# A change to a kernel

A Trainium2 kernel in raw Bass. Each change is traced through the code before it is run; then its result is given, and at the end why.

## The kernel

This version passes the check below. Parts that the changes do not touch are left out, as marked.

~~~python
import concourse.bass as bass
from concourse import mybir
from contextlib import ExitStack
FP32 = mybir.dt.float32
INT32 = mybir.dt.int32
UINT32 = mybir.dt.uint32
ALU = mybir.AluOpType
ACT = mybir.ActivationFunctionType
AX = mybir.AxisListType
P = 128
B, T, H = 64, 128, 128
G = 4
NG = B // G
GW = G * T
# ... lines 15 to 21 left out
HP = 32
HC = P // HP
NC = HEADS // HC
E2, F2 = 8, 512
C2 = F2 // P
E3, F3 = 32, 32
# ... lines 28 to 31 left out
STEPS = 8
def pipelined(eng, n, parts):
    depth = max(lag for lag, _ in parts)
    first = depth + 2 + depth % 2
    def one(j):
        for lag, emit in parts:
            if 0 <= j - lag < n:
                emit(j - lag, (j - lag) % 2, (j - lag) // 2)
    for j in range(first):
        one(j)
    with eng.Fori(first // 2, n // 2) as half:
        for u in range(2):
            for lag, emit in parts:
# ... lines 45 to 50 stand in the diff
    eng.wait_ge(sem, (i - (lag - 1)) * per)
def program(nc, a, out):
    ctx = ExitStack()
    with ctx:
        def sb(name, shape, dt=FP32):
            return ctx.enter_context(nc.sbuf_tensor(name, shape, dt))
# ... lines 57 to 60 left out
        def lb(name, shape, dt=FP32):
            return layers[0].enter_context(nc.sbuf_tensor(name, shape, dt))
        held = []
# ... lines 64 to 68 left out
        def sems(phase, names):
            release()
            held.extend(nc.alloc_semaphore(name=f"{phase}_{n}") for n in names.split())
            return type("Signals", (), dict(zip(names.split(), held)))
        X = sb("X", [P, B * H])
        AT = sb("AT", [P, B * T])
        FEAT = sb("FEAT", [P, B * T])
        AUX = sb("AUX", [P, B * T + B])
        EXP = sb("EXP", [P, 6144])
        BANKS = ctx.enter_context(nc.psum_tensor("BANKS", [P, 8, 512], FP32))
        PS = [BANKS[:, k, :] for k in range(8)]
        ident = sb("ident", [P, P])
        ones = sb("ones", [P, P])
        iota8 = sb("iota8", [P, 8])
# ... lines 83 to 85 left out
        STATS = sb("STATS", [P, 2, G, 6])
        MV = sb("MV", [P, 2, G, 2])
        RS = sb("RS", [P, 2, 5, G])
        STATSB = sb("STATSB", [P, 2, G, 6])
        MVB = sb("MVB", [P, 2, G, 2])
        RSB = sb("RSB", [P, 2, 2, G])
        WA = sb("WA", [P, 2, GW])
        WB = sb("WB", [P, 2, GW])
        WC = sb("WC", [P, 2, GW])
        WD = sb("WD", [P, 2, GW])
# ... lines 96 to 101 stand in the diff
        def tile(t, k):
            return t[:, k * T:(k + 1) * T]
        weights = {}
        w_shapes = dict(rel=(H, H), root=(H, H), g0=(H, 1), be0=(H, 1), b0=(H, 1))
        def weight(name, shape, src, eng, sem):
            weights[name] = lb("w_" + name, shape)
            eng.dma_start(weights[name][:], src).then_inc(sem, 16)
        def column(v):
            return v.rearrange("(p a) -> p a", a=1)
        setup = type("Signals", (), {n: ctx.enter_context(nc.semaphore("setup_" + n)) for n in ("zero", "const", "load")})
        def wait_apart(eng, sem, value):
            value = value if isinstance(value, int) else eng.to_reg(value)
            eng.wait_ge(setup.const, 1)
            eng.wait_ge(sem, value)
        def statistics(v, i, par, stats, mv, s_raw, s_mv):
# ... lines 117 to 123 left out
        def inverse_deviation(pool, i, par, mv, rs, s_mv, s_var, s_rstd):
            pool.wait_ge(s_mv, i + 1)
            pool.tensor_tensor(rs[:, par, 0, :], mv[:, par, :, 1], epsilon[:], ALU.add).then_inc(s_var, 1)
            pool.wait_ge(s_var, i + 1)
            pool.tensor_tensor(rs[:, par, 1, :], rs[:, par, 0, :], mhalf[:], ALU.pow).then_inc(s_rstd, 1)
        def normalise(v, i, par, dst, mv, rs, row, s_done):
# ... lines 130 to 133 left out
        def transpose4(pe, ps, src, s_done):
            for k in range(G):
                last = pe.transpose(tile(ps, k), tile(src, k), ident[:])
            last.then_inc(s_done, 1)
        s = setup
        load0 = s.load
        with nc.Block() as block:
            @block.gpsimd
            def _(pool):
# ... lines 143 to 148 left out
                pool.affine_select(out=ident[:], in_=ident[:], compare_op=ALU.not_equal, fill=1.0, base=0,
                                   pattern=[[-1, P]], channel_multiplier=1).then_inc(s.const, 1)
# ... lines 151 to 176 left out
                def stats(i, par, half):
                    wait_apart(v, (s.in0, s.in1)[par], 32 * half + 32)
                    statistics(v, i, par, STATS, MV, s.raw, s.mv)
# ... lines 180 to 243 left out
                def xT(i, par, half):
                    pe.wait_ge(s.xn2, i + 1)
                    reused(pe, s.xT, i, 1)
                    transpose4(pe, PS[5], WE[:, par], s.x_ps)
# ... lines 248 to 266 left out
                def xT(i, par, half):
                    act.wait_ge(s.x_ps, i + 1)
                    dst = FEAT_v[:, G * i:G * i + G, :] if isinstance(i, int) else FEAT_v[:, bass.ds(i * G, G), :]
                    act.copy(dst, PS[5].rearrange("p (b t) -> p b t", b=G)).then_inc(s.xT, 1)
# ... lines 271 to 294 left out
            def _(pool):
                pool.memset(HS[:, 0:B], 0.0).then_inc(s.zero, 1)
                pool.memset(cell[:, 1, :], 0.0).then_inc(s.zero, 1)
# ... lines 298 to 385 left out
                def load(i, par, half):
                    reused(sp, s.adjT_ps, i, 2)
                    sp.dma_start(STAGE[:, par].rearrange("p (b j) -> p b j", b=G),
                                 dgroup(adj_v, i)).then_inc((s.in0, s.in1)[par], 16)
# ... lines 390 to 396 left out
                def dev(i, par, half):
                    inverse_deviation(pool, i, par, MV, RS, s.mv, s.var, s.rstd)
# ... lines 399 to 420 left out
                def norm(i, par, half):
                    v.wait_ge(s.rstd, i + 1)
                    reused(v, s.x_ps, i, 2)
                    normalise(v, i, par, WA, MV, RS, 1, s.xn)
# ... lines 425 to 446 left out
                def xT(i, par, half):
                    pe.wait_ge(s.xn, i + 1)
                    reused(pe, s.xT, i, 1)
                    transpose4(pe, PS[2], WA[:, par], s.x_ps)
# ... lines 451 to 481 left out
                def xT(i, par, half):
                    act.wait_ge(s.x_ps, i + 1)
                    reused(act, s.conv, i, 2)
                    act.copy(WB[:, par], PS[2]).then_inc(s.xT, 1)
# ... lines 486 to 515 left out
        scratch = nc.dram_tensor("scratch_b2", (B, H), FP32, kind="Internal").ap()
# ... lines 517 to 695 left out
                def norm(i, par, half):
                    reused(v, s.xb, i, 2)
                    v.tensor_scalar(XN1[:, par, 0:H], cols(X, i, H), cols(MEAN4, i, 1), cols(RSTD4, i, 1),
                                    ALU.subtract, ALU.mult).then_inc(s.xn, 1)
# ... lines 700 to 744 left out
                def dev(i, par, half):
                    inverse_deviation(pool, i, par, MV, RS, s.mv, s.var, s.rstd)
# ... lines 747 to 756 left out
                def stats(i, par, half):
                    statistics(v, i, par, STATS, MV, s.raw, s.mv)
                def norm(i, par, half):
                    v.wait_ge(s.rstd, i + 1)
                    reused(v, s.x_ps, i, 2)
                    normalise(v, i, par, WA, MV, RS, 1, s.xn)
# ... lines 763 to 767 left out
                def xT(i, par, half):
                    pe.wait_ge(s.xn, i + 1)
                    reused(pe, s.xT, i, 1)
                    transpose4(pe, PS[0], WA[:, par], s.x_ps)
# ... lines 772 to 797 left out
        NEGMAX = lb("NEGMAX", [P, 2, HEADS])
        with nc.Block() as block:
# ... lines 800 to 809 left out
            def _(pe):
# ... lines 811 to 837 left out
                def product(i, par, half):
                    pe.wait_ge(s.vp, i + 1)
                    reused(pe, s.ot, i, 1)
                    for k in range(NC):
                        pe.wait_ge(s.pTa, 2 * i + k + 1)
                        for what in range(2):
                            for n in range(HC):
                                h = HC * (n % 2) + 2 * k + n // 2
                                lhsT = ones[:, 0:HP] if what else VP[:, par, h, :]
                                at = (2 * what + k) * T
# ... lines 848 to 861 left out
            def _(act):
# ... lines 863 to 866 left out
                def exps(i, par, half):
                    reused(act, s.pT, i, 2, 2)
                    for k in range(2):
                        act.wait_ge(s.top, 2 * i + k + 1)
                        for n in range(4):
                            j, c = 2 * k + n // 2, n % 2
                            last = act.activation(tile(EXS[:, par], 4 * k + n), tile(PS[j], c), ACT.Exp,
                                                  bias=NEGMAX[:, par, 4 * k + n:4 * k + n + 1])
# ... lines 875 to 877 left out
            def _(v):
# ... lines 879 to 885 left out
                def weigh(i, par, half):
                    reused(v, s.pv, i, 2)
                    for k in range(2):
                        v.wait_ge(s.pT, 2 * i + k + 1)
                        adj = cols(AT, i, T).unsqueeze(1).to_broadcast([P, 4, T])
                        v.scalar_tensor_tensor(PTA[:, par, 4 * k * T:4 * (k + 1) * T].rearrange("p (n t) -> p n t", n=4),
                                               adj, ADJ_EPS, PS[4 + k].rearrange("p (n t) -> p n t", n=4),
                                               ALU.add, ALU.mult).then_inc(s.pTa, 1)
                def divide(i, par, half):
                    v.wait_ge(s.pv, i + 1)
                    v.reciprocal(INV[:, par, 0:NC * T], PS[7][:, NC * T:2 * NC * T]).then_inc(s.inv, 1)
                    v.wait_ge(s.inv, i + 1)
                    reused(v, s.y, i, 2)
                    v.tensor_tensor(OT[:, par, 0:NC * T], PS[7][:, 0:NC * T], INV[:, par, 0:NC * T], ALU.mult).then_inc(s.ot, 1)
                def add(i, par, half):
                    v.wait_ge(s.y, i + 1)
# ... lines 902 to 978 stand in the diff
                    for k in range(G):
# ... lines 980 to 1102 stand in the diff
        b3g = lb("b3g", [H, 1])
        rw3 = lb("rw3", [H, E3])
        rb3 = lb("rb3", [P, E3])
        iota32 = lb("iota32", [P, E3])
        LG3 = lb("LG3", [P, 2, G, E3])
        TOP3 = lb("TOP3", [P, 2, G, 8])
# ... lines 1109 to 1114 left out
        with nc.Block() as block:
            @block.sync
            def _(sp):
                sp.dma_start(w3[:], a["L3_gnn_weight"]).then_inc(s.w, 16)
                sp.dma_start(b3g[:], column(a["L3_gnn_bias"])).then_inc(s.w, 16)
                sp.dma_start(rw3[:], a["L3_ffn_router_w_T"]).then_inc(s.w, 16)
                sp.dma_start(rb3[:], a["L3_ffn_router_b"].partition_broadcast(P)).then_inc(s.w, 16)
                sp.dma_start(b2_3[:], a["L3_ffn_b2"]).then_inc(s.w, 16)
            @block.gpsimd
# ... lines 1124 to 1129 stand in the diff
                    inverse_deviation(pool, i, par, MVB, RSB, s.mv2, s.var2, s.rstd2)
# ... lines 1131 to 1137 stand in the diff
                    pe.wait_ge(s.xn, i + 1)
                    reused(pe, s.xT, i, 1)
                    transpose4(pe, PS[0], WA[:, par], s.x_ps)
                def support(i, par, half):
                    pe.wait_ge(s.xT, i + 1)
                    reused(pe, s.sw, i, 1)
# ... lines 1144 to 1161 left out
                def logits(i, par, half):
# ... lines 1163 to 1167 left out
                def hot(i, par, half):
# ... lines 1169 to 1177 left out
            def _(act):
                def xT(i, par, half):
                    act.wait_ge(s.x_ps, i + 1)
                    reused(act, s.sw_ps, i, 2)
                    act.copy(WB[:, par], PS[0]).then_inc(s.xT, 1)
                def support(i, par, half):
                    act.wait_ge(s.sw_ps, i + 1)
                    reused(act, s.conv, i, 2)
                    act.copy(WC2[:, par], PS[1]).then_inc(s.sw, 1)
                def relu(i, par, half):
                    act.wait_ge(s.conv, i + 1)
                    reused(act, s.back, i, 2)
                    act.activation(WD[:, par], PS[2], ACT.Relu, bias=b3g[:]).then_inc(s.relu, 1)
                def feat(i, par, half):
                    act.wait_ge(s.f_ps, i + 1)
                    reused(act, s.keep, i, 2)
                    reused(act, s.lg_ps, i, 2)
                    act.copy(WF[:, par], PS[4]).then_inc(s.f, 1)
                def hot(i, par, half):
                    act.wait_ge(s.hT_ps, i + 1)
                    act.copy(cols(HOT_T, i), PS[6][0:E3, :]).then_inc(s.hot_T, 1)
                act.wait_ge(s.w, 5 * 16)
# ... lines 1200 to 1205 stand in the diff
                    v.wait_ge(s.rstd, i + 1)
                    reused(v, s.x_ps, i, 2)
                    normalise(v, i, par, WA, MV, RS, 1, s.xn)
                def add(i, par, half):
                    v.wait_ge(s.back, i + 1)
                    v.tensor_tensor(cols(X, i), cols(X, i), PS[3], ALU.add).then_inc(s.x1, 1)
                    wait_apart(v, s.x1, i + 1)
                    statistics(v, i, par, STATSB, MVB, s.raw2, s.mv2)
                def norm2(i, par, half):
# ... lines 1215 to 1217 left out
                def top(i, par, half):
                    v.wait_ge(s.lg_ps, i + 1)
                    v.tensor_tensor(LG3[:, par], PS[5][:, 0:G * E3].rearrange("p (g e) -> p g e", g=G),
                                    rb3[:].unsqueeze(1).to_broadcast([P, G, E3]), ALU.add).then_inc(s.lg, 1)
# ... lines 1222 to 1228 left out
                    last.then_inc(s.idx, 1)
                    v.wait_ge(s.idx, i + 1)
                    v.tensor_copy(IDXG3[:, par], IDX3[:, par]).then_inc(s.idf, 1)
                    v.wait_ge(s.idf, i + 1)
# ... lines 1233 to 1235 left out
                    last.then_inc(s.hot, 1)
                v.wait_ge(s.w, 5 * 16)
                v.tensor_scalar(dw[:], w3[:], SPARSITY, None, ALU.is_gt).then_inc(s.pos, 1)
                v.tensor_scalar(dwn[:], w3[:], -SPARSITY, None, ALU.is_lt).then_inc(s.neg, 1)
                v.wait_ge(s.neg, 1)
                v.wait_ge(s.pos, 1)
                v.tensor_tensor(w3[:], dw[:], dwn[:], ALU.subtract).then_inc(s.dw, 1)
# ... lines 1243 to 1249 stand in the diff
        W2_3 = EXP[:, HID:2 * HID].rearrange("p (c d) -> p c d", c=C3)
        GATE = EXP[0:E3, 2 * HID:3 * HID]
        H3 = EXP[:, 3 * HID:3 * HID + 4 * GW].rearrange("p (a n) -> p a n", a=4)
        with nc.Block() as block:
            @block.sync
            def _(sp):
# ... lines 1256 to 1258 left out
                sp.dma_start(GATE, a["L3_ffn_b1"].rearrange("e f -> (e f)").partition_broadcast(E3)).then_inc(s.gb, 16)
            @block.gpsimd
            def _(pool):
                pool.wait_ge(s.gb, 16)
                pool.affine_select(out=GATE, in_=GATE, compare_op=ALU.is_ge, fill=NONE, base=0, pattern=[[1, HID]],
                                   channel_multiplier=-F3).then_inc(s.g1, 1)
                pool.wait_ge(s.g1, 1)
                pool.affine_select(out=GATE, in_=GATE, compare_op=ALU.is_ge, fill=NONE, base=F3 - 1, pattern=[[-1, HID]],
                                   channel_multiplier=F3).then_inc(s.g2, 1)
            @block.tensor
            def _(pe):
                def up(i, c):
# ... lines 1271 to 1275 left out
                def down(i, c, par):
# ... lines 1277 to 1301 left out
            def _(act):
# ... lines 1303 to 1312 left out
                def result(i, par):
                    act.wait_ge(s.hid, (i + 1) * C3)
                    reused(act, s.back, i, 2)
                    act.activation(WD[:, par], PS[4 + par], ACT.Relu).then_inc(s.y, 1)
# ... lines 1317 to 1320 left out
            def _(v):
                def add(i, par, half):
                    v.wait_ge(s.back, i + 1)
                    v.tensor_tensor(cols(X, i), cols(X, i), PS[6], ALU.add).then_inc(s.x1, 1)
                pipelined(v, NG, [(0, add)])
# ... lines 1326 to 1336 left out
def kernel(**inputs):
# ... lines 1338 to 1342 left out
    for name, value in inputs.items():
        v = np.ascontiguousarray(value)
        arrays["in_" + name] = v
        aps[name] = nc.dram_tensor("in_" + name, v.shape, mybir.dt.from_np(v.dtype), kind="ExternalInput").ap()
    b1 = np.ascontiguousarray(np.asarray(inputs["L1_ffn_b1"]).reshape(E1 * C1, P).T)
    arrays["in_L1_ffn_b1_T"] = b1
    aps["L1_ffn_b1_T"] = nc.dram_tensor("in_L1_ffn_b1_T", b1.shape, FP32, kind="ExternalInput").ap()
    for name in ("Wq", "Wk", "Wv", "Wo"):
# ... lines 1351 to 1357 stand in the diff
    out = nc.dram_tensor("out_x", (B, T, H), FP32, kind="ExternalOutput").ap()
    program(nc, aps, out)
    return run_bass_kernel_spmd(nc, [arrays], core_ids=[0]).results[0]["out_x"]
~~~

## The check

Each version is built for the chip and then run in the instruction-level simulator with its race detector on. The run must end, and the outputs must be finite and agree with the reference within bounds. A version can fail by a data race, a semaphore race, a deadlock, NaN or inf, wrong values, a read of memory that it has not written, or a refusal by the build. The simulator fills memory that was never written with NaN and refuses most reads of bytes that still belong to an earlier tile.

## Change 1, to the kernel above

~~~diff
--- before.py
+++ after.py
@@ -45,6 +45,14 @@
                 emit(2 * half + (u - lag), (u - lag) % 2, half + (u - lag) // 2)
     for j in range(n, n + depth):
         one(j)
+def in_turn(n, parts):
+    depth = max(lag for lag, _ in parts)
+    for j in range(n + depth):
+        for lag, emit in parts:
+            if 0 <= j - lag < n:
+                emit(j - lag)
+def unrolled(n, parts):
+    in_turn(n, [(lag, lambda i, emit=emit: emit(i, i % 2, i // 2)) for lag, emit in parts])
 def reused(eng, sem, i, lag, per=1):
     if isinstance(i, int) and i < lag:
         return
@@ -96,6 +104,8 @@
         WC2 = sb("WC2", [P, 2, GW])
         WF = sb("WF", [P, 2, GW])
         WE = sb("WE", [P, 2, GW])
+        GATES = sb("GATES", [P, 2, B])
+        POS = sb("POS", [P, 2, B], INT32)
         def cols(t, i, w=GW, at=0, n=None):
             n = w if n is None else n
             return t[:, i * w + at:i * w + at + n] if isinstance(i, int) else t[:, bass.ds(i * w + at, n)]
@@ -902,77 +912,148 @@
                     v.tensor_tensor(cols(X, i, H), cols(X, i, H), PS[4][:, 0:H], ALU.add).then_inc(s.x1, 1)
                 pipelined(v, B, [(1, tops), (2, weigh), (2, divide), (3, add)])
         layer()
-        s = sems("rt2", "w one raw mv var rstd xn x_ps xT keep lg_ps lg top idx idf d th w2 w1 m1 mask")
-        NE = E2 + 1
+        s = sems("rt2", "w blank ctab raw mv var rstd xn x_ps xT lg_ps lg top idx idf d th w2 oh m ms car rk rb pp pf pos sent "
+                        "h_ps gelu y add")
         wr2 = lb("wr2", [H, E2])
-        MASK = lb("MASK", [P, B, NE])
         LG = lb("LG", [P, 2, G, E2])
         TOP = lb("TOP", [P, 2, G, 8])
         IDX = lb("IDX", [P, 2, G, 8], UINT32)
-        IDXG = lb("IDXG", [P, 2, G, 8])
-        TH = lb("TH", [P, 2, 4, G])
-        M1 = lb("M1", [P, 2, 2, G, E2])
-        b1_2 = lb("b1_2", [P, NE * C2])
-        b2_2 = lb("b2_2", [NE, H])
+        IDXG = lb("IDXG", [P, 2, G, 2])
+        TH = lb("TH", [P, 2, 2, G])
+        OH = lb("OH", [P, NG, G, 2, E2])
+        PFA = lb("PFA", [P, NG, G, 2])
+        MR = lb("MR", [P, 4, G, E2])
+        MS = lb("MS", [P, E2])
+        CAR = lb("CAR", [P, 4, E2])
+        RB = lb("RB", [P, G, E2])
+        PP = lb("PP", [P, G, 2, E2])
+        EBASE = lb("EBASE", [P, G, E2])
+        UPPER = lb("UPPER", [P, P])
+        b1_2 = lb("b1_2", [P, C2])
+        B1P = lb("B1P", [E2, F2])
+        B2BC = lb("B2BC", [P, E2, H])
+        B2SH = lb("B2SH", [P, H])
         W1_2 = AUX[:, 0:E2 * F2].rearrange("p (e f) -> p e f", e=E2)
         W2_2 = AUX[:, E2 * F2:2 * E2 * F2].rearrange("p (c d) -> p c d", d=H)
         W1_sh, W2_sh = WC[:, 0], WC[:, 1].rearrange("p (c d) -> p c d", d=H)
+        HSH = EXP[:, 0:2 * C2 * GW].rearrange("p (a n) -> p a n", a=2)
+        CAP2 = B * T + P
+        NONE2 = lb("NONE2", [P, H])
+        ROWS2 = E2 * CAP2 + E2 * P
+        sent2 = nc.dram_tensor("scratch_sent2", (ROWS2, H), FP32, kind="Internal").ap()
+        NT2 = 2 * B * T // P + E2
+        made2 = nc.dram_tensor("scratch_made2", (NT2 * P, H), FP32, kind="Internal").ap()
+        load_sh = ctx.enter_context(nc.semaphore("load_sh"))
         load_e2 = ctx.enter_context(nc.semaphore("load_e2"))
         with nc.Block() as block:
             @block.sync
             def _(sp):
                 sp.dma_start(wr2[:], a["L2_ffn_Wr"]).then_inc(s.w, 16)
-                sp.dma_start(W1_sh, a["L2_ffn_W1s"]).then_inc(load_e2, 16)
-                sp.dma_start(W2_sh, a["L2_ffn_W2s"].rearrange("(c p) d -> p c d", p=P)).then_inc(load_e2, 16)
+                sp.dma_start(W1_sh, a["L2_ffn_W1s"]).then_inc(load_sh, 16)
+                sp.dma_start(W2_sh, a["L2_ffn_W2s"].rearrange("(c p) d -> p c d", p=P)).then_inc(load_sh, 16)
+                sp.dma_start(b1_2[:], a["L2_ffn_b1s_T"]).then_inc(load_sh, 16)
                 sp.dma_start(W1_2, a["L2_ffn_W1p"].rearrange("e d f -> d e f")).then_inc(load_e2, 16)
                 sp.dma_start(W2_2, a["L2_ffn_W2p"].rearrange("e (c p) d -> p (e c) d", p=P)).then_inc(load_e2, 16)
-                sp.dma_start(b1_2[:, 0:E2 * C2], a["L2_ffn_b1p_T"]).then_inc(load_e2, 16)
-                sp.dma_start(b1_2[:, E2 * C2:], a["L2_ffn_b1s_T"]).then_inc(load_e2, 16)
-                sp.dma_start(b2_2[0:E2, :], a["L2_ffn_b2p"]).then_inc(load_e2, 16)
-                sp.dma_start(b2_2[E2:NE, :], a["L2_ffn_b2s"].rearrange("(o h) -> o h", o=1)).then_inc(load_e2, 16)
+                sp.dma_start(B1P[:], a["L2_ffn_b1p"]).then_inc(load_e2, 16)
+                sp.dma_start(B2BC[:].rearrange("p e d -> p (e d)"),
+                             a["L2_ffn_b2p"].rearrange("e d -> (e d)").partition_broadcast(P)).then_inc(load_e2, 16)
+                sp.dma_start(B2SH[:], a["L2_ffn_b2s"].partition_broadcast(P)).then_inc(load_e2, 16)
+                sp.wait_ge(s.ctab, 2)
+                for k in range(E2):
+                    sp.dma_start(sent2[E2 * CAP2 + k * P:E2 * CAP2 + (k + 1) * P, :], NONE2[:]).then_inc(s.blank, 16)
+                sp.wait_ge(s.blank, E2 * 16)
             @block.gpsimd
             def _(pool):
-                pool.memset(MASK[:, :, E2:NE], 1.0).then_inc(s.one, 1)
-                def dev(i, par, half):
-                    inverse_deviation(pool, i, par, MV, RS, s.mv, s.var, s.rstd)
-                def keep(i, par, half):
-                    pool.wait_ge(s.xT, i + 1)
-                    pool.tensor_copy(cols(FEAT, i), WB[:, par]).then_inc(s.keep, 1)
-                pipelined(pool, NG, [(0, dev), (2, keep)])
+                pool.iota(EBASE[:], [[0, G], [CAP2, E2]], base=0, channel_multiplier=0, allow_small_or_imprecise_dtypes=True)
+                pool.memset(NONE2[:], 0.0)
+                pool.memset(CAR[:, 0, :], 0.0).then_inc(s.ctab, 1)
+                pool.affine_select(out=UPPER[:], in_=ones[:], compare_op=ALU.is_gt, fill=0.0, base=0,
+                                   pattern=[[1, P]], channel_multiplier=-1).then_inc(s.ctab, 1)
+                def dev(i):
+                    inverse_deviation(pool, i, i % 2, MV, RS, s.mv, s.var, s.rstd)
+                def send(i):
+                    pool.wait_ge(s.pos, i + 1)
+                    for k in range(G):
+                        b = G * i + k
+                        for n in range(2):
+                            pool.indirect_dma_start(out=sent2, out_offset=bass.IndirectOffsetOnAxis(ap=POS[:, n, b:b + 1], axis=0),
+                                                    in_=cols(FEAT, b, H), in_offset=None).then_inc(s.sent, 16)
+                in_turn(NG, [(0, dev), (7, send)])
+                pool.wait_ge(s.sent, 2 * B * 16)
             @block.tensor
             def _(pe):
-                def xT(i, par, half):
+                def xT(i):
                     pe.wait_ge(s.xn, i + 1)
                     reused(pe, s.xT, i, 1)
-                    transpose4(pe, PS[0], WA[:, par], s.x_ps)
-                def logits(i, par, half):
+                    transpose4(pe, PS[0], cols(FEAT, i), s.x_ps)
+                def logits(i):
                     pe.wait_ge(s.xT, i + 1)
                     reused(pe, s.lg, i, 1)
                     for k in range(G):
-                        last = pe.matmul(PS[1][:, k * E2:(k + 1) * E2], tile(WB[:, par], k), wr2[:], start=True, stop=True)
+                        last = pe.matmul(PS[1][:, k * E2:(k + 1) * E2], tile(WB[:, i % 2], k), wr2[:], start=True, stop=True)
                     last.then_inc(s.lg_ps, 1)
+                def up(i):
+                    if i == 0:
+                        pe.wait_ge(load_sh, 3 * 16)
+                    for c in range(C2):
+                        u = i * C2 + c
+                        reused(pe, s.gelu, u, 2)
+                        pe.matmul(PS[2 + c % 2], W1_sh[:, c * P:(c + 1) * P], WB[:, i % 2], start=True, stop=True
+                                  ).then_inc(s.h_ps, 1)
+                def down(i):
+                    pe.wait_ge(s.gelu, (i + 1) * C2)
+                    reused(pe, s.add, i, 2)
+                    for k in range(G):
+                        for c in range(C2):
+                            last = pe.matmul(tile(PS[4 + i % 2], k), HSH[:, i % 2, c * GW + k * T:c * GW + (k + 1) * T],
+                                             W2_sh[:, c, :], start=(c == 0), stop=(c == C2 - 1))
+                    last.then_inc(s.y, 1)
+                def rank(i):
+                    pe.wait_ge(s.m, i + 1)
+                    if i:
+                        pe.wait_ge(s.car, i)
+                        pe.wait_ge(s.rb, i)
+                    dst = PS[6][:, 0:G * E2]
+                    pe.matmul(dst, UPPER[:], MR[:, i % 4].rearrange("p g e -> p (g e)"), start=True, stop=False, skip_group_check=True)
+                    for k in range(G - 1):
+                        rest = MR[:, i % 4, k, :].unsqueeze(1).to_broadcast([P, G - 1 - k, E2])
+                        pe.matmul(PS[6][:, (k + 1) * E2:G * E2].rearrange("p (g e) -> p g e", e=E2), ones[:], rest,
+                                  start=False, stop=False, skip_group_check=True)
+                    before = CAR[:, i % 4, :].unsqueeze(1).to_broadcast([P, G, E2])
+                    pe.matmul(dst.rearrange("p (g e) -> p g e", e=E2), ones[:], before,
+                              start=False, stop=True, skip_group_check=True).then_inc(s.rk, 1)
                 pe.wait_ge(s.w, 16)
-                pipelined(pe, NG, [(2, logits), (1, xT)])
+                pe.wait_ge(s.ctab, 2)
+                in_turn(NG, [(1, xT), (2, logits), (2, up), (5, rank), (3, down)])
             @block.scalar
             def _(act):
-                def xT(i, par, half):
+                def xT(i):
                     act.wait_ge(s.x_ps, i + 1)
-                    reused(act, s.keep, i, 2)
+                    reused(act, s.h_ps, i, 2, C2)
                     reused(act, s.lg_ps, i, 2)
-                    act.copy(WB[:, par], PS[0]).then_inc(s.xT, 1)
-                def th(i, par, half):
+                    act.copy(WB[:, i % 2], PS[0]).then_inc(s.xT, 1)
+                def gelu(i):
+                    if i == 0:
+                        act.wait_ge(load_sh, 3 * 16)
+                    reused(act, s.y, i, 2)
+                    for c in range(C2):
+                        act.wait_ge(s.h_ps, i * C2 + c + 1)
+                        act.activation(HSH[:, i % 2, c * GW:(c + 1) * GW], PS[2 + c % 2], ACT.Gelu,
+                                       bias=b1_2[:, c:c + 1]).then_inc(s.gelu, 1)
+                def th(i):
                     act.wait_ge(s.d, i + 1)
-                    act.activation(TH[:, par, 1, :], TH[:, par, 0, :], ACT.Tanh, scale=0.5).then_inc(s.th, 1)
-                pipelined(act, NG, [(3, th), (1, xT)])
+                    act.activation(TH[:, i % 2, 1, :], TH[:, i % 2, 0, :], ACT.Tanh, scale=0.5).then_inc(s.th, 1)
+                in_turn(NG, [(1, xT), (3, th), (2, gelu)])
             @block.vector
             def _(v):
-                def stats(i, par, half):
-                    statistics(v, i, par, STATS, MV, s.raw, s.mv)
-                def norm(i, par, half):
+                def stats(i):
+                    statistics(v, i, i % 2, STATS, MV, s.raw, s.mv)
+                def norm(i):
                     v.wait_ge(s.rstd, i + 1)
-                    reused(v, s.x_ps, i, 2)
-                    normalise(v, i, par, WA, MV, RS, 1, s.xn)
-                def top(i, par, half):
+                    normalise(v, i, 0, cols(FEAT, i).rearrange("p (o n) -> p o n", o=1), MV[:, i % 2:i % 2 + 1],
+                              RS[:, i % 2:i % 2 + 1], 1, s.xn)
+                def top(i):
+                    par = i % 2
                     v.wait_ge(s.lg_ps, i + 1)
                     v.tensor_copy(LG[:, par].rearrange("p g e -> p (g e)"), PS[1][:, 0:G * E2]).then_inc(s.lg, 1)
                     wait_apart(v, s.lg, i + 1)
@@ -980,123 +1061,221 @@
                         last = v.max(TOP[:, par, k, :], LG[:, par, k, :])
                     last.then_inc(s.top, 1)
                     wait_apart(v, s.top, i + 1)
+                    reused(v, s.th, i, 2)
+                    v.tensor_tensor(TH[:, par, 0, :], TOP[:, par, :, 1], TOP[:, par, :, 0], ALU.subtract).then_inc(s.d, 1)
                     for k in range(G):
                         last = v.max_index(IDX[:, par, k, :], TOP[:, par, k, :], LG[:, par, k, :])
                     last.then_inc(s.idx, 1)
-                    v.tensor_tensor(TH[:, par, 0, :], TOP[:, par, :, 1], TOP[:, par, :, 0], ALU.subtract).then_inc(s.d, 1)
+                def choice(i):
+                    par, ring = i % 2, i % 4
                     v.wait_ge(s.idx, i + 1)
-                    v.tensor_copy(IDXG[:, par], IDX[:, par]).then_inc(s.idf, 1)
-                def masks(i, par, half):
+                    v.tensor_copy(IDXG[:, par], IDX[:, par, :, 0:2]).then_inc(s.idf, 1)
                     v.wait_ge(s.th, i + 1)
-                    v.tensor_scalar(TH[:, par, 2, :], TH[:, par, 1, :], -0.5, 0.5, ALU.mult, ALU.add).then_inc(s.w1, 1)
-                    v.tensor_scalar(TH[:, par, 3, :], TH[:, par, 1, :], 0.5, 0.5, ALU.mult, ALU.add).then_inc(s.w2, 1)
+                    v.tensor_scalar(GATES[:, 0, G * i:G * i + G], TH[:, par, 1, :], -0.5, 0.5, ALU.mult, ALU.add)
+                    v.tensor_scalar(GATES[:, 1, G * i:G * i + G], TH[:, par, 1, :], 0.5, 0.5, ALU.mult, ALU.add).then_inc(s.w2, 1)
                     v.wait_ge(s.idf, i + 1)
-                    v.wait_ge(s.w2, i + 1)
-                    for n in range(2):
-                        for k in range(G):
-                            last = v.tensor_scalar(M1[:, par, n, k, :], iota8[:], IDXG[:, par, k, n:n + 1],
-                                                   TH[:, par, 2 + n, k:k + 1], ALU.is_equal, ALU.mult)
-                    last.then_inc(s.m1, 1)
-                    v.wait_ge(s.m1, i + 1)
-                    dst = MASK[:, G * i:G * i + G, 0:E2] if isinstance(i, int) else MASK[:, bass.ds(i * G, G), 0:E2]
-                    v.tensor_tensor(dst, M1[:, par, 0], M1[:, par, 1], ALU.add).then_inc(s.mask, 1)
-                pipelined(v, NG, [(1, norm), (0, stats), (2, top), (3, masks)])
-        s = sems("ex2", "mg mT_ps mT h_ps gelu y acc")
-        ORDER = [E2] + list(range(E2))
-        HB2 = EXP[:].rearrange("p (a n) -> p a n", a=3)
-        MG, MT = WD[:, 0, 0:G * NE], WE[0:NE, 0, 0:GW]
-        w1_of = lambda e: W1_sh if e == E2 else W1_2[:, e, :]
-        w2_of = lambda e, c: W2_sh[:, c, :] if e == E2 else W2_2[:, e * C2 + c, :]
-        def units(eng, part, tail=None):
-            for n in range(NE):
-                part(0, n, n)
-            with eng.Fori(1, NG) as g:
-                for n in range(NE):
-                    part(g, n, g * NE + n)
-            if tail:
-                tail()
+                    v.tensor_tensor(OH[:, i], iota8[:].unsqueeze(1).unsqueeze(1).to_broadcast([P, G, 2, E2]),
+                                    IDXG[:, par].unsqueeze(3).to_broadcast([P, G, 2, E2]), ALU.is_equal).then_inc(s.oh, 1)
+                    v.wait_ge(s.oh, i + 1)
+                    reused(v, s.rk, i, 3)
+                    v.tensor_tensor(MR[:, ring], OH[:, i, :, 0, :], OH[:, i, :, 1, :], ALU.add).then_inc(s.m, 1)
+                    v.wait_ge(s.m, i + 1)
+                    v.reduce_sum(MS[:], MR[:, ring].rearrange("p g e -> p e g"), AX.X).then_inc(s.ms, 1)
+                    v.wait_ge(s.ms, i + 1)
+                    v.tensor_tensor(CAR[:, (i + 1) % 4, :], CAR[:, ring, :], MS[:], ALU.add).then_inc(s.car, 1)
+                def place(i):
+                    v.wait_ge(s.rk, i + 1)
+                    v.tensor_tensor(RB[:].rearrange("p g e -> p (g e)"), PS[6][:, 0:G * E2],
+                                    EBASE[:].rearrange("p g e -> p (g e)"), ALU.add).then_inc(s.rb, 1)
+                    v.wait_ge(s.rb, i + 1)
+                    v.tensor_tensor(PP[:], OH[:, i], RB[:].unsqueeze(2).to_broadcast([P, G, 2, E2]), ALU.mult).then_inc(s.pp, 1)
+                    v.wait_ge(s.pp, i + 1)
+                    v.reduce_sum(PFA[:, i], PP[:], AX.X).then_inc(s.pf, 1)
+                    v.wait_ge(s.pf, i + 1)
+                    v.tensor_copy(POS[:, :, G * i:G * i + G].rearrange("p n g -> p g n"), PFA[:, i]).then_inc(s.pos, 1)
+                def add(i):
+                    v.wait_ge(s.y, i + 1)
+                    v.tensor_tensor(cols(X, i), cols(X, i), PS[4 + i % 2], ALU.add).then_inc(s.add, 1)
+                v.wait_ge(s.ctab, 2)
+                in_turn(NG, [(1, norm), (0, stats), (3, top), (6, place), (4, choice), (4, add)])
+        s = sems("ex2", "tot sh zr blank w1 b0 ai bi nt tri cu ge sel prp prv dd row ex oneh bb bt b2 tab in0 in1 in2 in3 in4 in5 t_ps xT h_ps "
+                        "gelu y_ps y out0 out1 out2 out3")
+        R_IN, R_OUT, R_H = 6, 4, 3
+        s_in = (s.in0, s.in1, s.in2, s.in3, s.in4, s.in5)
+        s_out = (s.out0, s.out1, s.out2, s.out3)
+        room = lambda at, n: EXP[:, at:at + n]
+        XI = FEAT[:, 0:R_IN * H].rearrange("p (a n) -> p a n", a=R_IN)
+        XTI = FEAT[:, 1024:1024 + 3 * P].rearrange("p (a n) -> p a n", a=3)
+        YO = FEAT[:, 2048:2048 + R_OUT * H].rearrange("p (a n) -> p a n", a=R_OUT)
+        HR = FEAT[:, 4096:4096 + R_H * F2].rearrange("p (a n) -> p a n", a=R_H)
+        W1R = FEAT[:, 6144:6144 + 3 * F2].rearrange("p (a n) -> p a n", a=3)
+        GE = room(0, NT2 * E2).rearrange("p (t e) -> p t e", e=E2)
+        PRP = room(1200, NT2 * E2).rearrange("p (t e) -> p t e", e=E2)
+        TT = room(2400, NT2)
+        SHIFT = lb("SHIFT", [P, E2])
+        SHT = room(3700, 2 * B)
+        PREV, TOE, DD, ROWF, ONEH = (room(2600 + 200 * k, NT2) for k in range(5))
+        BT = room(4096, C2 * NT2).rearrange("p (c t) -> p c t", c=C2)
+        ZROW = lb("ZROW", [P, E2], INT32)
+        AI = lb("AI", [P, E2], INT32)
+        BI = lb("BI", [P, E2], INT32)
+        NTF = lb("NTF", [P, E2])
+        TRI = lb("TRI", [P, E2, E2])
+        CUP = lb("CUP", [P, E2, E2])
+        CUM = lb("CUM", [P, E2])
+        PIDX = lb("PIDX", [P, 1])
+        EOF = lb("EOF", [P, NT2])
+        EOFI = lb("EOFI", [P, NT2], INT32)
+        ROWI = lb("ROWI", [P, NT2], INT32)
         with nc.Block() as block:
             @block.gpsimd
             def _(pool):
-                def mask(i):
-                    reused(pool, s.mT_ps, i, 1)
-                    src = cols(MASK[:].rearrange("p b e -> p (b e)"), i, G * NE)
-                    pool.tensor_copy(MG, src).then_inc(s.mg, 1)
-                mask(0)
-                with pool.Fori(1, NG) as i:
-                    mask(i)
+                pool.iota(TT, [[1, NT2]], base=0, channel_multiplier=0, allow_small_or_imprecise_dtypes=True)
+                pool.iota(PIDX[:], [[0, 1]], base=0, channel_multiplier=1, allow_small_or_imprecise_dtypes=True)
+                pool.memset(TRI[:], 1.0).then_inc(s.b0, 1)
+                pool.wait_ge(s.b0, 1)
+                pool.affine_select(out=TRI[:], in_=TRI[:], compare_op=ALU.is_ge, fill=0.0, base=0,
+                                   pattern=[[1, E2], [-1, E2]], channel_multiplier=0).then_inc(s.tri, 1)
+                def first(t):
+                    e = pool.value_load(EOFI[0:1, t:t + 1], min_val=0, max_val=E2 - 1)
+                    reused(pool, s.h_ps, t, 3)
+                    pool.tensor_copy(W1R[:, t % 3, :], W1_2[:, bass.ds(e, 1), :].rearrange("p a f -> p (a f)")).then_inc(s.w1, 1)
+                pool.wait_ge(load_e2, 5 * 16)
+                pool.wait_ge(s.tab, 1)
+                in_turn(NT2, [(0, first)])
+            @block.sync
+            def _(sp):
+                def load(t):
+                    r = sp.value_load(ROWI[0:1, t:t + 1], min_val=0, max_val=ROWS2 - P)
+                    reused(sp, s.t_ps, t, R_IN)
+                    sp.dma_start(XI[:, t % R_IN, :], sent2[bass.ds(r, P), :]).then_inc(s_in[t % R_IN], 16)
+                def store(t):
+                    sp.wait_ge(s.y, t + 1)
+                    sp.dma_start(made2[t * P:(t + 1) * P, :], YO[:, t % R_OUT, :]).then_inc(s_out[t % R_OUT], 16)
+                sp.wait_ge(s.zr, 1)
+                for e in range(E2):
+                    r = sp.value_load(ZROW[0:1, e:e + 1], min_val=0, max_val=ROWS2 - P)
+                    sp.dma_start(sent2[bass.ds(r, P), :], NONE2[:]).then_inc(s.blank, 16)
+                sp.wait_ge(s.tab, 1)
+                sp.wait_ge(s.blank, E2 * 16)
+                in_turn(NT2, [(0, load), (4, store)])
+                for k in range(R_OUT):
+                    sp.wait_ge(s_out[k], 16 * (NT2 // R_OUT))
             @block.tensor
             def _(pe):
-                def up(g, n, u):
-                    e = ORDER[n]
+                pe.matmul(PS[7][:, 0:E2], ones[:], CAR[:, NG % 4, :], start=True, stop=True).then_inc(s.tot, 1)
+                pe.wait_ge(s.oneh, 1)
+                for c in range(C2):
+                    last = pe.matmul(PS[6 + c // 2][:, (c % 2) * 256:(c % 2) * 256 + NT2], B1P[:, c * P:(c + 1) * P], ONEH[0:E2, :],
+                                     start=True, stop=True)
+                last.then_inc(s.bb, 1)
+                def turn(t):
+                    pe.wait_ge(s_in[t % R_IN], 16 * (t // R_IN + 1))
+                    reused(pe, s.xT, t, 2)
+                    pe.transpose(PS[t % 2][:, 0:P], XI[:, t % R_IN, :], ident[:]).then_inc(s.t_ps, 1)
+                def up(t):
+                    pe.wait_ge(s.xT, t + 1)
+                    pe.wait_ge(s.w1, t + 1)
+                    reused(pe, s.gelu, t, 2)
                     for c in range(C2):
-                        if not isinstance(u, int) or u >= 1:
-                            pe.wait_ge(s.gelu, (u - 1) * C2 + c + 1)
-                        pe.matmul(PS[c], w1_of(e)[:, c * P:(c + 1) * P], cols(FEAT, g), start=True, stop=True
-                                  ).then_inc(s.h_ps, 1)
-                def down(g, n, u):
-                    e = ORDER[n]
-                    pe.wait_ge(s.gelu, (u + 1) * C2)
-                    reused(pe, s.acc, u, 3)
-                    shared = e == E2
-                    if shared:
-                        pe.wait_ge(s.mT, g + 1)
-                    for k in range(G):
-                        out_k = tile(PS[4 + n % 3], k)
-                        if shared:
-                            pe.matmul(out_k, tile(MT, k), b2_2[:], start=True, stop=False)
-                        for c in range(C2):
-                            last = pe.matmul(out_k, HB2[:, n % 3, c * GW + k * T:c * GW + (k + 1) * T], w2_of(e, c),
-                                             start=(c == 0 and not shared), stop=(c == C2 - 1))
-                    last.then_inc(s.y, 1)
-                def step(g, n, u):
-                    if n == 0:
-                        pe.wait_ge(s.mg, g + 1)
-                        reused(pe, s.mT, g, 1)
-                        for k in range(G):
-                            last = pe.transpose(PS[7][0:NE, k * T:(k + 1) * T], MG[:, k * NE:(k + 1) * NE], ident[:])
-                        last.then_inc(s.mT_ps, 1)
-                    up(g, n, u)
-                    if n:
-                        down(g, n - 1, u - 1)
-                    elif not (isinstance(u, int) and u == 0):
-                        down(g - 1, NE - 1, u - 1)
-                pe.wait_ge(load_e2, 8 * 16)
-                units(pe, step, lambda: down(NG - 1, NE - 1, NG * NE - 1))
+                        last = pe.matmul(tile(PS[2 + t % 2], c), W1R[:, t % 3, c * P:(c + 1) * P],
+                                         XTI[:, t % 3, :], start=True, stop=True)
+                    last.then_inc(s.h_ps, 1)
+                def down(t):
+                    e = pe.value_load(EOFI[0:1, t:t + 1], min_val=0, max_val=E2 - 1)
+                    pe.wait_ge(s.gelu, t + 1)
+                    reused(pe, s.y, t, 2)
+                    for c in range(C2):
+                        last = pe.matmul(PS[4 + t % 2][:, 0:H], tile(HR[:, t % R_H], c),
+                                         W2_2.rearrange("p c d -> p (c d)")[:, bass.ds(e * F2 + c * H, H)],
+                                         start=(c == 0), stop=(c == C2 - 1))
+                    last.then_inc(s.y_ps, 1)
+                pe.wait_ge(load_e2, 5 * 16)
+                pe.wait_ge(s.tab, 1)
+                in_turn(NT2, [(0, turn), (1, up), (2, down)])
             @block.scalar
             def _(act):
-                def gelu(g, n, u):
-                    if n == 0:
-                        act.wait_ge(s.mT_ps, g + 1)
-                        if not isinstance(g, int):
-                            act.wait_ge(s.y, (g - 1) * NE + 1)
-                        act.copy(MT, PS[7][0:NE, :]).then_inc(s.mT, 1)
-                    e = ORDER[n]
-                    reused(act, s.y, u, 3)
+                def gelu(t):
+                    act.wait_ge(s.h_ps, t + 1)
+                    reused(act, s.y_ps, t, R_H)
                     for c in range(C2):
-                        act.wait_ge(s.h_ps, u * C2 + c + 1)
-                        act.activation(HB2[:, n % 3, c * GW:(c + 1) * GW], PS[c], ACT.Gelu,
-                                       bias=b1_2[:, e * C2 + c:e * C2 + c + 1]).then_inc(s.gelu, 1)
-                act.wait_ge(load_e2, 8 * 16)
-                units(act, gelu)
+                        last = act.activation(tile(HR[:, t % R_H], c), tile(PS[2 + t % 2], c), ACT.Gelu,
+                                              bias=BT[:, c, t:t + 1])
+                    last.then_inc(s.gelu, 1)
+                act.wait_ge(s.bt, 1)
+                in_turn(NT2, [(1, gelu)])
             @block.vector
             def _(v):
-                def acc(g, n, u):
-                    e = ORDER[n]
-                    v.wait_ge(s.y, u + 1)
-                    reused(v, s.acc, u, 1)
-                    if e == E2:
-                        last = v.tensor_tensor(cols(X, g), cols(X, g), PS[4 + n % 3], ALU.add)
-                    else:
-                        for k in range(G):
-                            x = cols(X, g, GW, k * H, H)
-                            m = cols(MASK[:].rearrange("p b e -> p (b e)"), g, G * NE, k * NE + e, 1)
-                            last = v.scalar_tensor_tensor(x, tile(PS[4 + n % 3], k), m, x, ALU.mult, ALU.add)
-                    last.then_inc(s.acc, 1)
-                units(v, acc)
+                v.wait_ge(s.tot, 1)
+                v.tensor_tensor(ZROW[:], PS[7][:, 0:E2], EBASE[:, 0, :], ALU.add).then_inc(s.zr, 1)
+                v.tensor_scalar(AI[:], PS[7][:, 0:E2], float(P - 1), None, ALU.add).then_inc(s.ai, 1)
+                v.wait_ge(s.ai, 1)
+                v.tensor_scalar(BI[:], AI[:], 7, None, ALU.arith_shift_right).then_inc(s.bi, 1)
+                v.wait_ge(s.bi, 1)
+                v.tensor_copy(NTF[:], BI[:]).then_inc(s.nt, 1)
+                v.wait_ge(s.nt, 1)
+                v.wait_ge(s.tri, 1)
+                v.tensor_tensor(CUP[:], TRI[:], NTF[:].unsqueeze(1).to_broadcast([P, E2, E2]), ALU.mult).then_inc(s.cu, 1)
+                v.wait_ge(s.cu, 1)
+                v.reduce_sum(CUM[:], CUP[:], AX.X).then_inc(s.cu, 1)
+                v.wait_ge(s.cu, 2)
+                v.tensor_tensor(GE, TT.unsqueeze(2).to_broadcast([P, NT2, E2]), CUM[:].unsqueeze(1).to_broadcast([P, NT2, E2]),
+                                ALU.is_ge).then_inc(s.ge, 1)
+                v.wait_ge(s.ge, 1)
+                v.reduce_sum(TOE, GE, AX.X).then_inc(s.sel, 1)
+                v.tensor_tensor(PRP, GE, NTF[:].unsqueeze(1).to_broadcast([P, NT2, E2]), ALU.mult).then_inc(s.prp, 1)
+                v.wait_ge(s.prp, 1)
+                v.reduce_sum(PREV, PRP, AX.X).then_inc(s.prv, 1)
+                v.wait_ge(s.sel, 1)
+                v.tensor_scalar(EOF[:], TOE, float(E2 - 1), None, ALU.min).then_inc(s.ex, 1)
+                v.wait_ge(s.prv, 1)
+                v.tensor_tensor(DD, TT, PREV, ALU.subtract).then_inc(s.dd, 1)
+                v.wait_ge(s.ex, 1)
+                v.tensor_scalar(ONEH, EOF[:], PIDX[:, 0:1], None, ALU.is_equal).then_inc(s.oneh, 1)
+                v.tensor_copy(EOFI[:], EOF[:]).then_inc(s.ex, 1)
+                v.wait_ge(s.dd, 1)
+                v.tensor_scalar(DD, DD, float(P), None, ALU.mult).then_inc(s.dd, 1)
+                v.wait_ge(s.dd, 2)
+                v.scalar_tensor_tensor(ROWF, TOE, float(CAP2), DD, ALU.mult, ALU.add).then_inc(s.row, 1)
+                v.wait_ge(s.ex, 2)
+                v.wait_ge(s.row, 1)
+                v.tensor_copy(ROWI[:], ROWF).then_inc(s.tab, 1)
+                v.wait_ge(load_e2, 5 * 16)
+                v.tensor_tensor(B2BC[:], B2BC[:], B2SH[:].unsqueeze(1).to_broadcast([P, E2, H]), ALU.add).then_inc(s.b2, 1)
+                v.wait_ge(s.bb, 1)
+                v.tensor_copy(BT[:, 0:2, :], PS[6].rearrange("p (c t) -> p c t", c=2)[:, :, 0:NT2])
+                v.tensor_copy(BT[:, 2:4, :], PS[7].rearrange("p (c t) -> p c t", c=2)[:, :, 0:NT2]).then_inc(s.bt, 1)
+                def xT(t):
+                    v.wait_ge(s.t_ps, t + 1)
+                    reused(v, s.h_ps, t, 3)
+                    v.tensor_copy(XTI[:, t % 3, :], PS[t % 2][:, 0:P]).then_inc(s.xT, 1)
+                def result(t):
+                    e = v.value_load(EOFI[0:1, t:t + 1], min_val=0, max_val=E2 - 1)
+                    v.wait_ge(s.y_ps, t + 1)
+                    if t >= R_OUT:
+                        v.wait_ge(s_out[t % R_OUT], 16 * (t // R_OUT))
+                    v.tensor_tensor(YO[:, t % R_OUT, :], PS[4 + t % 2][:, 0:H],
+                                    B2BC[:].rearrange("p e d -> p (e d)")[:, bass.ds(e * H, H)], ALU.add).then_inc(s.y, 1)
+                def places():
+                    v.scalar_tensor_tensor(SHIFT[:], CUM[:], float(P), EBASE[:, 0, :], ALU.mult, ALU.subtract).then_inc(s.sh, 1)
+                    v.wait_ge(s.sh, 1)
+                    v.scalar_tensor_tensor(SHIFT[:], NTF[:], -float(P), SHIFT[:], ALU.mult, ALU.add).then_inc(s.sh, 1)
+                    v.wait_ge(s.sh, 2)
+                    rows = OH[:].rearrange("p i g n e -> p (i g n) e")
+                    v.tensor_tensor(rows, rows, SHIFT[:].unsqueeze(1).to_broadcast([P, 2 * B, E2]), ALU.mult).then_inc(s.sh, 1)
+                    v.wait_ge(s.sh, 3)
+                    v.reduce_sum(SHT, rows, AX.X).then_inc(s.sh, 1)
+                    v.wait_ge(s.sh, 4)
+                    v.tensor_tensor(SHT, SHT, PFA[:].rearrange("p i g n -> p (i g n)"), ALU.add).then_inc(s.sh, 1)
+                    v.wait_ge(s.sh, 5)
+                    v.tensor_copy(POS[:].rearrange("p n b -> p b n"), SHT.rearrange("p (b n) -> p b n", n=2))
+                v.wait_ge(s.b2, 1)
+                in_turn(NT2, [(0, xT), (2, result), (3, lambda t: places() if t == NT2 // 2 else None)])
         layer()
         s = sems("l3", "w raw mv var rstd xn x_ps xT sw_ps sw conv relu back x1 raw2 mv2 var2 rstd2 xn2 f_ps f keep "
-                       "lg_ps lg top idx idf hot hT_ps hot_T pos neg dw dws g1 g2")
+                       "lg_ps lg top idx idf hot hT_ps hot_T pos neg dw dws g1 g2 got0 got1 got2 half used")
+        s_got = (s.got0, s.got1, s.got2)
+        GOT = EXP[:, 0:3 * 2 * GW].rearrange("p (a n k) -> p a n k", a=3, n=2)
         dw = lb("dw", [H, H])
         dwn = lb("dwn", [H, H])
         w3 = lb("w3", [H, H])
@@ -1124,6 +1303,14 @@
             def _(pool):
                 pool.iota(iota32[:], [[1, E3]], base=0, channel_multiplier=0, allow_small_or_imprecise_dtypes=True
                           ).then_inc(s.g1, 1)
+                def fetch(i, par, half):
+                    reused(pool, s.used, i, 3)
+                    for n in range(2):
+                        for k in range(G):
+                            b = G * i + k
+                            pool.indirect_dma_start(out=GOT[:, i % 3, n, k * H:(k + 1) * H], out_offset=None, in_=made2,
+                                                    in_offset=bass.IndirectOffsetOnAxis(ap=POS[:, n, b:b + 1], axis=0)
+                                                    ).then_inc(s_got[i % 3], 16)
                 def dev(i, par, half):
                     inverse_deviation(pool, i, par, MV, RS, s.mv, s.var, s.rstd)
                 def dev2(i, par, half):
@@ -1131,7 +1318,7 @@
                 def keep(i, par, half):
                     pool.wait_ge(s.f, i + 1)
                     pool.tensor_copy(cols(FEAT, i), WF[:, par]).then_inc(s.keep, 1)
-                pipelined(pool, NG, [(0, dev), (2, dev2), (4, keep)])
+                unrolled(NG, [(0, fetch), (2, dev), (4, dev2), (6, keep)])
             @block.tensor
             def _(pe):
                 def xT(i, par, half):
@@ -1200,6 +1387,16 @@
                 pipelined(act, NG, [(2, relu), (1, xT), (1, support), (3, feat), (5, hot)])
             @block.vector
             def _(v):
+                def combine(i, par, half):
+                    v.wait_ge(s_got[i % 3], 2 * G * 16 * (i // 3 + 1))
+                    for n in range(2):
+                        for k in range(G):
+                            b = G * i + k
+                            x = cols(X, b, H)
+                            last = v.scalar_tensor_tensor(x, GOT[:, i % 3, n, k * H:(k + 1) * H], GATES[:, n, b:b + 1], x,
+                                                          ALU.mult, ALU.add)
+                        last.then_inc((s.half, s.used)[n], 1)
+                        v.wait_ge((s.half, s.used)[n], i + 1)
                 def stats(i, par, half):
                     statistics(v, i, par, STATS, MV, s.raw, s.mv)
                 def norm(i, par, half):
@@ -1243,7 +1440,7 @@
                 v.wait_ge(s.dw, 1)
                 v.tensor_scalar(dw[:], w3[:], SPARSITY, None, ALU.mult).then_inc(s.dws, 1)
                 v.wait_ge(s.g1, 1)
-                pipelined(v, NG, [(3, norm2), (1, norm), (0, stats), (2, add), (4, top)])
+                unrolled(NG, [(3, norm2), (1, norm), (0, combine), (0, stats), (2, add), (4, top)])
         s = sems("ex3", "w gb g1 g2 h_ps h hid y back x1")
         HID = E3 * F3
         W1_3 = EXP[:, 0:HID].rearrange("p (c n) -> p c n", c=C3)
@@ -1351,7 +1548,7 @@
         wt = np.ascontiguousarray(np.asarray(inputs["L2_gnn_" + name]).T)
         arrays[f"in_L2_gnn_{name}_T"] = wt
         aps[f"L2_gnn_{name}_T"] = nc.dram_tensor(f"in_L2_gnn_{name}_T", wt.shape, FP32, kind="ExternalInput").ap()
-    for name, shape in (("L2_ffn_b1p", (E2 * C2, P)), ("L2_ffn_b1s", (C2, P)), ("L3_ffn_router_w", (E3, H))):
+    for name, shape in (("L2_ffn_b1s", (C2, P)), ("L3_ffn_router_w", (E3, H))):
         wt = np.ascontiguousarray(np.asarray(inputs[name]).reshape(shape).T)
         arrays[f"in_{name}_T"] = wt
         aps[f"{name}_T"] = nc.dram_tensor(f"in_{name}_T", wt.shape, FP32, kind="ExternalInput").ap()
~~~

### Trace

1. Hunks, in order.
   - Helpers `in_turn` and `unrolled` are added.
   - Persistent `GATES` and `POS` are added.
   - Block rt2 is rewritten: the shared expert runs on PS[2..5], ranks on PS[6], and an indirect scatter writes DRAM `sent2`. Loads signal `load_sh` and `load_e2`.
   - Block ex2 is rewritten: tile tables, 136 expert tiles, `sent2` in and `made2` out, rings in FEAT, scratch in EXP.
   - l3 gains `fetch` and `combine`, the semaphores got0..2, half and used, and `GOT` in EXP. Its pool and vector loops are unrolled.
   - The host no longer transposes `L2_ffn_b1p`.

2. Rank arithmetic. UPPER keeps ones where j-p>0, so the first matmul counts earlier partitions. The ones matmuls add earlier k and the carry. All write PS[6] columns 0:32 in one group, and only the first has start=True, so they accumulate. Is CAR overwritten early? `reused(v, s.rk, i, 3)` gives rk>=i-2, so rank i-3, the last reader of CAR[(i+1)%4], is finished. At i=0 the carry is the memset slot 0. After i=15 the total sits in slot 16%4=0, which ex2 reads as `CAR[:, NG % 4, :]`. Correct.

3. Does rt2 deadlock? In vector turn j, top(j-3) needs logits(j-3) from PE turn j-1, which needs lg of top(j-4), from vector turn j-1. place(j-6) needs rank(j-6), from PE turn j-1, which needs choice(j-6) (vector turn j-2) and place(j-7) (vector turn j-1). choice(j-4) needs th(j-4), scalar turn j-1. add(j-4) needs down(j-4), PE turn j-1, which needs add(j-6). Each edge points to an earlier turn or an earlier item, so no cycle forms.

4. Banks in rt2. PS[0] is held by s.xT, PS[1] by s.lg, PS[2]/[3] by gelu>=u-1, PS[4]/[5] by s.add and PS[6] by `pe.wait_ge(s.rb, i)`. Every rewrite follows the reader's increment.

5. Scatter range. CAP2 = 8192+128 = 8320 and ROWS2 = 66560+1024 = 67584. Ranks are unique per expert, so indices do not repeat. The pool waits `s.sent, 2 * B * 16` = 2048, the full sum of 128 DMAs, so FEAT and POS are free afterwards.

6. Are all `sent2` rows that ex2 reads written? Tile t of expert e starts at e*8320+128*(t-PREV). The tail past the count is filled from ZROW with 128 zero rows, and sp waits for blank = 128 before loading. Used tiles number 128 to 135 of 136, so unused ones take rows from 66560 on, at most 8 blocks, blanked in rt2. No unwritten row is read.

7. Ex2 rings. XI has 6 slots and load t waits t_ps>=t-5. XTI has 3 with h_ps>=t-2, HR 3 with y_ps>=t-2, W1R 3 with h_ps>=t-2, and YO 4 with one semaphore per slot. FEAT offsets are 0-768, 1024-1408, 2048-2560, 4096-5632 and 6144-7680; none overlap. The final out wait is 16*34, and 136/4=34. Turn order: result(j-2) needs down(j-2) in PE turn j, which needs up(j-1) and xT(j-1), earlier in vector order. It runs through.

8. `places` runs once at t=68. SHIFT = 128*CUM - EBASE - 128*NTF, so PFA plus SHIFT becomes the compact row. OH, PFA and POS have no other reader in that block, and the scatters that read POS have completed. The mixing weights sum to 1, so B2SH folded into every row of B2BC counts once. Values hold.

9. The tables in ex2. TOE, PREV and DD chain through sel, prp, prv, dd and row; EOFI is ready before tab. PE then does `pe.wait_ge(s.oneh, 1)` and runs `pe.matmul(PS[6 + c // 2]..., B1P[:, c * P:(c + 1) * P], ONEH[0:E2, :])`. Who wrote B1P? The rt2 DMA `sp.dma_start(B1P[:], a["L2_ffn_b1p"]).then_inc(load_e2, 16)`. PE's `pe.wait_ge(load_e2, 5 * 16)` stands below this matmul, after `down` is defined.

10. Does another path carry load_e2 to that read? The vector engine signals oneh before its own `v.wait_ge(load_e2, 5 * 16)`, which follows tab. The pool's load_e2 wait follows s.tri, the last pool increment the vector chain needs before oneh. In rt2 no engine waits on load_e2; sp ends on `sp.wait_ge(s.blank, E2 * 16)`, which counts other DMAs. The block end is an engine-side join, and no printed line shows it collecting DMA completions; explicit end waits for sent, blank and out point the other way.

11. Could blank stand in for it? The blank DMAs follow B1P on the same sp queue. The Trainium skill's DMA page says that completion is not FIFO per issuing engine and that the completion semaphore is the ordering an author has. It also says that an increment lands after earlier writes of the same SDMA engine. A 128-partition blank copy spans 16 engines, so on silicon the B1P bytes have very probably landed. Whether the detector derives an order from that is not printed. By semaphores alone, the write and the PE read have no edge.

12. Other consumers of that load: B2BC is read after load_e2, W1_2 after the pool's wait, W2_2 after PE's wait, and the rt2 shared weights after load_sh = 48. Only B1P lacks its wait.

13. l3. fetch i waits used>=i-2 and the slot semaphore target is 128*(i//3+1), so one stream per slot. Pool turn j+1 serves dev(j-1) and dev2(j-3) for vector turn j; its fetch(j+1) needs combine(j-2), done earlier. keep(j-6) needs feat(j-6), whose norm2 ran in vector turn j-3. No cycle. GOT spans EXP 0-3072.

14. Space. The printed persistent tensors plus rt2 and ex2 tiles sum to about 204,148 bytes of about 212,800, leaving about 8,700 for the unseen ones. It likely fits.

15. Weighing. Arithmetic, rings, turn orders and row ranges close. The one open access is B1P, read by PE with load_e2 waited only later. Its bytes should be there in time, so values would not suffer; the forecast is that the race detector reports a read unordered with its DMA write, with real doubt because the same-queue blank wait may be accepted as the order.

Verdict before the run: it fails with a data race (chance of passing: 42 in 100).

### Result

The version passed the check. It also gave the right result on a Trainium2 chip.

## Why change 1 passed

A near version was refused by the build:

~~~text
AssertionError: a register-held lhsT / LDWEIGHTS address is not supported with float32 operands
  line 1143, in program: @block.tensor
  line 1175, in _: in_turn(NT2, [(0, turn), (1, up), (2, down)])
  line 53, in in_turn: emit(j - lag)
  line 1160, in up: last = pe.matmul(tile(PS[2 + t % 2], c),
~~~

From that version to this one (the hunks that bear on the fault; 7 others are left out):

~~~diff
--- before.py
+++ after.py
@@ -956,7 +959,12 @@
                              a["L2_ffn_b2p"].rearrange("e d -> (e d)").partition_broadcast(P)).then_inc(load_e2, 16)
                 sp.dma_start(B2SH[:], a["L2_ffn_b2s"].partition_broadcast(P)).then_inc(load_e2, 16)
+                sp.wait_ge(s.ctab, 2)
+                for k in range(E2):
+                    sp.dma_start(sent2[E2 * CAP2 + k * P:E2 * CAP2 + (k + 1) * P, :], NONE2[:]).then_inc(s.blank, 16)
+                sp.wait_ge(s.blank, E2 * 16)
             @block.gpsimd
             def _(pool):
                 pool.iota(EBASE[:], [[0, G], [CAP2, E2]], base=0, channel_multiplier=0, allow_small_or_imprecise_dtypes=True)
+                pool.memset(NONE2[:], 0.0)
                 pool.memset(CAR[:, 0, :], 0.0).then_inc(s.ctab, 1)
                 pool.affine_select(out=UPPER[:], in_=ones[:], compare_op=ALU.is_gt, fill=0.0, base=0,
@@ -1092,7 +1099,6 @@
                 v.wait_ge(s.ctab, 2)
                 in_turn(NG, [(1, norm), (0, stats), (3, top), (6, place), (4, choice), (4, add)])
-        s = sems("ex2", "tot b0 ai bi nt tri cu ge sel prp prv dd row ex oneh bb bt b2 tab in0 in1 in2 in3 in4 in5 t_ps xT h_ps "
+        s = sems("ex2", "tot sh zr blank w1 b0 ai bi nt tri cu ge sel prp prv dd row ex oneh bb bt b2 tab in0 in1 in2 in3 in4 in5 t_ps xT h_ps "
                         "gelu y_ps y out0 out1 out2 out3")
-        NT2 = 2 * B * T // P + E2
         R_IN, R_OUT, R_H = 6, 4, 3
         s_in = (s.in0, s.in1, s.in2, s.in3, s.in4, s.in5)
@@ -1103,9 +1109,13 @@
         YO = FEAT[:, 2048:2048 + R_OUT * H].rearrange("p (a n) -> p a n", a=R_OUT)
         HR = FEAT[:, 4096:4096 + R_H * F2].rearrange("p (a n) -> p a n", a=R_H)
+        W1R = FEAT[:, 6144:6144 + 3 * F2].rearrange("p (a n) -> p a n", a=3)
         GE = room(0, NT2 * E2).rearrange("p (t e) -> p t e", e=E2)
         PRP = room(1200, NT2 * E2).rearrange("p (t e) -> p t e", e=E2)
         TT = room(2400, NT2)
+        SHIFT = lb("SHIFT", [P, E2])
+        SHT = room(3700, 2 * B)
         PREV, TOE, DD, ROWF, ONEH = (room(2600 + 200 * k, NT2) for k in range(5))
         BT = room(4096, C2 * NT2).rearrange("p (c t) -> p c t", c=C2)
+        ZROW = lb("ZROW", [P, E2], INT32)
         AI = lb("AI", [P, E2], INT32)
         BI = lb("BI", [P, E2], INT32)
@@ -1127,15 +1137,26 @@
                 pool.affine_select(out=TRI[:], in_=TRI[:], compare_op=ALU.is_ge, fill=0.0, base=0,
                                    pattern=[[1, E2], [-1, E2]], channel_multiplier=0).then_inc(s.tri, 1)
+                def first(t):
+                    e = pool.value_load(EOFI[0:1, t:t + 1], min_val=0, max_val=E2 - 1)
+                    reused(pool, s.h_ps, t, 3)
+                    pool.tensor_copy(W1R[:, t % 3, :], W1_2[:, bass.ds(e, 1), :].rearrange("p a f -> p (a f)")).then_inc(s.w1, 1)
+                pool.wait_ge(load_e2, 5 * 16)
+                pool.wait_ge(s.tab, 1)
+                in_turn(NT2, [(0, first)])
             @block.sync
             def _(sp):
                 def load(t):
-                    r = sp.value_load(ROWI[0:1, t:t + 1], min_val=0, max_val=(E2 + 1) * CAP2 - P)
+                    r = sp.value_load(ROWI[0:1, t:t + 1], min_val=0, max_val=ROWS2 - P)
                     reused(sp, s.t_ps, t, R_IN)
                     sp.dma_start(XI[:, t % R_IN, :], sent2[bass.ds(r, P), :]).then_inc(s_in[t % R_IN], 16)
                 def store(t):
-                    r = sp.value_load(ROWI[0:1, t:t + 1], min_val=0, max_val=(E2 + 1) * CAP2 - P)
                     sp.wait_ge(s.y, t + 1)
-                    sp.dma_start(made2[bass.ds(r, P), :], YO[:, t % R_OUT, :]).then_inc(s_out[t % R_OUT], 16)
+                    sp.dma_start(made2[t * P:(t + 1) * P, :], YO[:, t % R_OUT, :]).then_inc(s_out[t % R_OUT], 16)
+                sp.wait_ge(s.zr, 1)
+                for e in range(E2):
+                    r = sp.value_load(ZROW[0:1, e:e + 1], min_val=0, max_val=ROWS2 - P)
+                    sp.dma_start(sent2[bass.ds(r, P), :], NONE2[:]).then_inc(s.blank, 16)
                 sp.wait_ge(s.tab, 1)
+                sp.wait_ge(s.blank, E2 * 16)
                 in_turn(NT2, [(0, load), (4, store)])
                 for k in range(R_OUT):
@@ -1154,10 +1175,9 @@
                     pe.transpose(PS[t % 2][:, 0:P], XI[:, t % R_IN, :], ident[:]).then_inc(s.t_ps, 1)
                 def up(t):
-                    e = pe.value_load(EOFI[0:1, t:t + 1], min_val=0, max_val=E2 - 1)
                     pe.wait_ge(s.xT, t + 1)
+                    pe.wait_ge(s.w1, t + 1)
                     reused(pe, s.gelu, t, 2)
                     for c in range(C2):
-                        last = pe.matmul(tile(PS[2 + t % 2], c),
-                                         W1_2.rearrange("p e f -> p (e f)")[:, bass.ds(e * F2 + c * P, P)],
+                        last = pe.matmul(tile(PS[2 + t % 2], c), W1R[:, t % 3, c * P:(c + 1) * P],
                                          XTI[:, t % 3, :], start=True, stop=True)
                     last.then_inc(s.h_ps, 1)
@@ -1187,7 +1207,6 @@
             @block.vector
             def _(v):
-                v.wait_ge(load_e2, 5 * 16)
-                v.tensor_tensor(B2BC[:], B2BC[:], B2SH[:].unsqueeze(1).to_broadcast([P, E2, H]), ALU.add).then_inc(s.b2, 1)
                 v.wait_ge(s.tot, 1)
+                v.tensor_tensor(ZROW[:], PS[7][:, 0:E2], EBASE[:, 0, :], ALU.add).then_inc(s.zr, 1)
                 v.tensor_scalar(AI[:], PS[7][:, 0:E2], float(P - 1), None, ALU.add).then_inc(s.ai, 1)
                 v.wait_ge(s.ai, 1)
@@ -1222,4 +1241,6 @@
                 v.wait_ge(s.row, 1)
                 v.tensor_copy(ROWI[:], ROWF).then_inc(s.tab, 1)
+                v.wait_ge(load_e2, 5 * 16)
+                v.tensor_tensor(B2BC[:], B2BC[:], B2SH[:].unsqueeze(1).to_broadcast([P, E2, H]), ALU.add).then_inc(s.b2, 1)
                 v.wait_ge(s.bb, 1)
                 v.tensor_copy(BT[:, 0:2, :], PS[6].rearrange("p (c t) -> p c t", c=2)[:, :, 0:NT2])
~~~

The place most easily broken is the per-expert weight in `up`. The expert number is known only at run time, from `EOFI`. The near version passed `W1_2...[:, bass.ds(e * F2 + c * P, P)]` as the stationary operand, and the build refused it: "a register-held lhsT / LDWEIGHTS address is not supported with float32 operands". The deciding rule comes from that message.

This version lets the pool take the register offset in `first`, which copies the chosen expert into `W1R[:, t % 3, :]`. The matmul then reads `W1R[:, t % 3, c * P:(c + 1) * P]`, a fixed address.

The ring is closed on both sides. The tensor engine waits `s.w1` for t + 1 before tile t. The pool's `reused(pool, s.h_ps, t, 3)` asks for h_ps of at least t - 2, so `up(t - 3)` has finished with the slot. W1R occupies FEAT columns 6144 to 7679, apart from HR, which ends at 5631.

`down` still uses a register, but on `W2_2` as the moving operand, which the message does not name; its lhsT is the fixed `HR` slot.

The pass and the correct chip result were both observed. A run of this version without the copy was not made.

The trace in hindsight. Step 15 went wrong. Steps 9 to 11 rightly saw that `B1P` is read before the tensor engine's `pe.wait_ge(load_e2, 5 * 16)`; the vector engine's earlier `load_e2` wait, which preceded `oneh` in the near version, had moved below `tab`. Step 15 then ranked the missing wait as a race.

Step 11 held most of the answer for the chip. The blank copies follow on the same sp queue, and `sp.wait_ge(s.blank, E2 * 16)` takes the full 128. The Trainium skill's DMA page says that each increment lands after every earlier write of its SDMA engine, and a 128-partition copy uses all 16. So, by that page, B1P has landed on the chip when sp ends rt2.

Step 10 rightly took the block end as an engine-side join. Within one ring a read or a write after an earlier write is not ordered, so the queue alone does not explain why the detector reported nothing; what did is not printed.

No step checked whether a register offset may address an fp32 lhsT; steps 7 and 12 only counted the W1R ring and its load. The space sum of 204,148 bytes recounts correctly.

To carry over. When a matmul operand is chosen by a run-time index, check which operand carries the register: this builder refuses it on a float32 lhsT. Before predicting stale bytes on the chip for a DMA-fed read, check whether a later full-count wait, covering all 16 SDMA engines, already implies the landing through its strongly ordered increments; the queue alone does not order a read after an earlier write.
